# A change to a kernel

A Trainium2 kernel in raw Bass. Each change is traced through the code before it is run; then its result is given, and at the end why.

## The inputs

From the reference program:

~~~python
kernel_name = 'mk_hybrid_d1_jaxref_r8_9cba43'
~~~

The reference program's inputs, by name, type and shape:

~~~text
L0_attn_a_x: float32 [32, 256, 128]
L0_attn_a_Wq: float32 [128, 128]
L0_attn_a_Wk: float32 [128, 128]
L0_attn_a_Wv: float32 [128, 128]
L0_attn_a_Walpha: float32 [128, 16]
L0_attn_a_Wbeta: float32 [128, 16]
L0_attn_a_A_log: float32 [16]
L0_attn_a_dt_bias: float32 [16]
L0_attn_a_Wgate: float32 [128, 128]
L0_attn_a_Wout: float32 [128, 128]
L0_attn_a_rms_w: float32 [8]
L0_attn_b_W_qkv: float32 [128, 384]
L0_attn_b_W_q_lsr: float32 [16, 8, 32]
L0_attn_b_W_k_lsr: float32 [16, 8, 32]
L0_attn_b_lsr_core: float32 [16, 32]
L0_attn_b_W_o: float32 [128, 128]
L0_ffn_Wg: float32 [128, 8]
L0_ffn_W1: float32 [8, 128, 512]
L0_ffn_b1: float32 [8, 512]
L0_ffn_W2: float32 [8, 512, 128]
L0_ffn_b2: float32 [8, 128]
~~~

## The kernel

This version passes the check below. Parts that the changes do not touch are left out, as marked.

~~~python
import math
from contextlib import ExitStack
import concourse.bass as bass
from concourse import mybir
F32 = mybir.dt.float32
F16 = mybir.dt.float16
BF16 = mybir.dt.bfloat16
ALU = mybir.AluOpType
ACT = mybir.ActivationFunctionType
AX_X = mybir.AxisListType.X
P = 128
E = 128
H = 16
D = E // H
B = 32
T = 256
# ... lines 17 to 75 left out
def scan(nc, ctx, A, ident, head_ones, bank):
    with ExitStack() as tmp:
        def sb(name, shape, dt=F32):
            return tmp.enter_context(nc.sbuf_tensor(name, shape, dt))
        def sem(name):
            return ctx.enter_context(nc.semaphore(name))
# ... lines 82 to 84 left out
        one = sb("one", [P, 1])
# ... lines 86 to 466 left out
        def _(dve):
# ... lines 468 to 473 left out
            def prep(name, i, p):
# ... lines 475 to 482 left out
                def hl(x):
# ... lines 484 to 577 left out
            def chunk(i, p):
# ... lines 579 to 589 left out
                for t in range(TC):
# ... lines 591 to 599 left out
                    v.tensor_tensor(prod[p][:, t, :, 0:D].rearrange("p (h i) j -> p h i j", h=HL), hij(prev),
                                    kabS[p][:, 32 * t:32 * t + 32].rearrange("p (h j) -> p h j", h=HL).unsqueeze(2)
                                    .to_broadcast([P, HL, D, D]), ALU.mult).then_inc(chain, 1)
# ... lines 603 to 607 left out
                    v.tensor_tensor(hij(outer[:, :]),
                                    delta[:, :].rearrange("p (h i) -> p h i", h=HL).unsqueeze(3)
                                    .to_broadcast([P, HL, D, D]), kt, ALU.mult).then_inc(chain, 1)
# ... lines 611 to 620 left out
NX = 8
F = 512
FC = F // P
NT = B * T // P
BS = 256
BR = BS // P
NB = 2 * NT // BR + NX
NS = NB * BS
NA = NS // P
TQ = 8
AHEAD = 4
ROUND = 1.5 * 2.0 ** 23
CB = B * T // BS
SPLIT = 8.0
BODY = 4
HSPLIT = 4.0
class Experts:
    def __init__(self, sb, sem):
# ... lines 639 to 645 stand in the diff
        self.gates = [sb(f"gates{k}", [P, NT]) for k in range(2)]
        self.wgate = sb("w_router", [P, NX])
        self.b1 = sb("b1_cols", [P, NX, FC])
        self.b2 = sb("b2_rows", [P, NX, P])
        self.b2_parts = sb("b2_parts", [3, NX, P], F16)
        self.ones3 = sb("ones3", [3, P], F16)
        self.before = sb("before", [P, P], F16)
        self.all16 = sb("all16", [P, P], F16)
        self.expert_m8 = sb("expert_m8", [P, NX])
        self.block_row = sb("block_row", [P, NB])
# ... lines 656 to 658 left out
        self.slot_tile = sb("slot_tile", [P, NA], F16)
        self.nth = sb("nth", [P, 2 * NT])
        self.row = sb("row", [P, 1])
def setup_experts(nc, ctx, tmp, block, A, X, ident, bank):
    def sb(name, shape, dt=F32):
        return tmp.enter_context(nc.sbuf_tensor(name, shape, dt))
    def sem(name):
        return ctx.enter_context(nc.semaphore(name))
# ... lines 667 to 673 left out
    split, b2_kept, small_in, b2_in, high, low, masked, iotas, copied, turned = (
        sem(n) for n in ("b2_split", "b2_kept", "small_in", "b2_in", "high", "low", "masked", "iotas", "copied", "turned"))
    @block.sync
    def _(sp):
        sp.dma_start(X.wgate[:, :], A["Wg"]).then_inc(small_in, 16)
        sp.dma_start(biases[:, :], A["b1"].rearrange("e (c p) -> (e c) p", c=FC)).then_inc(small_in, 16)
# ... lines 680 to 683 left out
        for k in range(3):
            sp.wait_ge(split, 1 + 2 * k + 1)
            sp.dma_start(X.b2_parts[k:k + 1, :, :].rearrange("o e d -> o (e d)"), b2_part[k][:, :]).then_inc(b2_kept, 16)
        sp.wait_ge(b2_kept, 16 * 3)
    @block.tensor
    def _(pe):
        pe.wait_ge(small_in, 16 * 2)
        n = NX * FC
        nc.tensor.transpose(bank[5][:, 0:n], biases[:, :], ident[0:n, 0:n]).then_inc(turned, 1)
    @block.gpsimd
    def _(pool):
# ... lines 695 to 710 left out
    def _(act):
# ... lines 712 to 714 left out
        for k, w in enumerate((X.w1, X.w2)):
            act.wait_ge(raw_in[k], 16)
            nc.scalar.activation(w[0][:, :, :, :].rearrange("p e c d -> p (e c d)"),
                                 raw[k][:, :, :].rearrange("p e f -> p (e f)"), ACT.Copy,
                                 scale=2.0 ** SPLIT).then_inc(high, 1)
    @block.vector
    def _(dve):
# ... lines 722 to 751 left out
def ffn(nc, ctx, A, X, ident, bank, name, src):
    with ExitStack() as tmp:
        def sb(n, shape, dt=F32):
            return tmp.enter_context(nc.sbuf_tensor(f"{name}_{n}", shape, dt))
        def sem(n):
            return own.get(f"{name}_{n}")
# ... lines 758 to 770 left out
        ce = sb("ce", [P, NX + 1])
        cnt, nb, bend, bstart, adj = (sb(n, [P, NX]) for n in ("cnt", "nb", "bend", "bstart", "adj"))
        over = sb("over", [P, NX, CB])
        past = sb("past", [P, NB, NX])
        blk = sb("blk", [P, NB])
        pos, tile, col = (sb(n, [P, 2, NT]) for n in ("pos", "tile", "col"))
        isb = [sb(f"isb{p}", [P, TQ, P], F16) for p in range(2)]
        isa = [sb(f"isa{p}", [P, TQ, 2, NA], F16) for p in range(2)]
        found = sb("found", [P, 2, NA])
        one, inverse, trow, held, tid, second, token = (sb(n, [P, NA]) for n in (
            "one", "inverse", "trow", "held", "tid", "second", "token"))
        tokeni = sb("tokeni", [P, NA], mybir.dt.int32)
        blki = sb("blki", [P, NB], mybir.dt.int32)
        xs = [sb(f"xs{p}", [P, BR, P]) for p in range(AHEAD)]
        xh, xl = ([sb(f"{n}{p}", [P, BS], F16) for p in range(2)] for n in ("xh", "xl"))
        h32 = [sb(f"h32_{p}", [P, FC, BS]) for p in range(2)]
        hh, hl = ([sb(f"{n}{p}", [P, FC, BS], F16) for p in range(2)] for n in ("hh", "hl"))
        ys = [sb(f"ys{p}", [P, BR, P]) for p in range(AHEAD)]
# ... lines 789 to 799 left out
        fetched = X.fetched
# ... lines 801 to 805 left out
        R = {n: k + 1 for k, n in enumerate(ROUTE)}
# ... lines 807 to 829 left out
        def expert(eng, regs, half, p):
            return eng.snap(regs[AHEAD * half + p], min_val=0, max_val=NX - 1)
        def back_by(i, p, n):
            return (i, p - n) if p >= n else (i - 1, p - n + AHEAD)
        def on_by(i, p, n):
            return (i, p + n) if p + n < AHEAD else (i + 1, p + n - AHEAD)
        def within(i, p, n):
            return not isinstance(i, int) or AHEAD * i + p + n < NB
        def last_group(i, p):
            return isinstance(i, int) and i == NG // 2 - 1 and p == 1
        def early(x):
            return isinstance(x, int) and x < 2
# ... lines 842 to 861 left out
            def fetch(j):
                for r in range(BR):
                    pool.indirect_dma_start(xs[j % AHEAD][:, r, :], None, A["normed"], bass.IndirectOffsetOnAxis(
                        ap=tokeni[:, BR * j + r:BR * j + r + 1], axis=0)).then_inc(fetched[j % AHEAD], 16)
# ... lines 866 to 893 left out
            def step(i, p):
                if not last_group(i, p):
                    turn_tokens(*((i, 1) if p == 0 else (i + 1, 0)))
                logits_of(i, p)
# ... lines 898 to 916 left out
            def turn(i, p):
                j, b = AHEAD * i + p, p % 2
                pe.wait_ge(fetched[p], 32 * (i + 1))
                if not early(j):
                    pe.wait_ge(x_low, j - 1)
                for r in range(BR):
                    ins = nc.tensor.transpose(ps_x[b][:, P * r:P * r + P], xs[p][:, r, :], ident[:, :])
                ins.then_inc(xT_ps, 1)
# ... lines 925 to 951 left out
            def step(i, p, half):
                up(i, p, expert(pe, regs, half, p))
                if p == AHEAD - 2 and within(i, 0, AHEAD):
                    load_experts(pe, regs, 1 - half, i + 1)
                if within(i, p, 2):
                    turn(*on_by(i, p, 2))
                if not (isinstance(i, int) and AHEAD * i + p < 1):
                    ii, pp = back_by(i, p, 1)
                    down(ii, pp, expert(pe, regs, half if p >= 1 else 1 - half, pp))
# ... lines 961 to 963 left out
        def _(act):
# ... lines 965 to 981 left out
            def step(i, p):
                if not last_group(i, p):
                    norm(*((i, 1) if p == 0 else (i + 1, 0)))
                copy(i, p)
# ... lines 986 to 988 left out
            def rows(i, p):
                act.wait_ge(onehots, 2 * i + p + 1)
                nc.scalar.activation(isa[p][:, :, 1, :], isa[p][:, :, 0, :], ACT.Copy, scale=X.row[:, :]).then_inc(rowed, 1)
# ... lines 992 to 994 left out
            def high(i, p):
                j, b = AHEAD * i + p, p % 2
                act.wait_ge(xT_ps, j + 1)
                if not early(j):
                    act.wait_ge(h_ps, FC * (j - 1))
                nc.scalar.activation(xh[b][:, :], bank[b][:, 0:BS], ACT.Copy).then_inc(x_high, 1)
            def relu(i, p, e):
                j, b = AHEAD * i + p, p % 2
                if not early(j):
                    act.wait_ge(h_low, 2 * (j - 1))
                for c in range(FC):
                    act.wait_ge(h_ps, FC * j + c // 2 * 2 + 2)
                    nc.scalar.activation(h32[b][:, c, :], bank[2 + 2 * b + c // 2][:, BS * (c % 2):BS * (c % 2) + BS],
                                         ACT.Relu, bias=X.b1[:, bass.ds(e, 1), c],
                                         scale=2.0 ** (HSPLIT - SPLIT)).then_inc(h_relu, 1)
            def high_half(i, p):
                j, b = AHEAD * i + p, p % 2
                act.wait_ge(h_relu, FC * j + FC)
                if not early(j):
                    act.wait_ge(y_ps, j - 1)
                nc.scalar.activation(hh[b][:, 2:4, :], h32[b][:, 2:4, :], ACT.Copy).then_inc(h_high1, 1)
# ... lines 1016 to 1018 left out
            def step(i, p, half):
                relu(i, p, expert(act, regs, half, p))
                high_half(i, p)
                if within(i, p, 2):
                    high(*on_by(i, p, 2))
                if p == AHEAD - 1 and within(i, 0, AHEAD):
                    load_experts(act, regs, 1 - half, i + 1)
            quads(act, step)
        @block.vector
        def _(dve):
# ... lines 1029 to 1057 left out
            def step(i, p):
                if not last_group(i, p):
                    measure(*((i, 1) if p == 0 else (i + 1, 0)))
                normalise(i, p)
                if not early(2 * i + p):
                    keep(i - 1, p)
# ... lines 1064 to 1067 left out
            def did(n, ins):
                ins.then_inc(route, 1)
                dve.wait_ge(route, R[n])
# ... lines 1071 to 1098 left out
            did("cnt", v.tensor_tensor(cnt[:, :], ce[:, 1:NX + 1], ce[:, 0:NX], ALU.subtract))
            did("over", v.tensor_tensor(over[:, :, :], cnt[:, :].unsqueeze(2).to_broadcast([P, NX, CB]),
                                        X.slot_row[:, :].unsqueeze(1).to_broadcast([P, NX, CB]), ALU.is_gt))
            did("nb", v.tensor_reduce(nb[:, :], over[:, :, :], AX_X, ALU.add))
            did("bend", v.tensor_tensor_scan(bend[:, :], X.onesrow[:, 0:NX], nb[:, :], 0.0, ALU.mult, ALU.add))
            did("bstart", v.tensor_tensor(bstart[:, :], bend[:, :], nb[:, :], ALU.subtract))
            did("adj", v.scalar_tensor_tensor(adj[:, :], bstart[:, :], float(BS), ce[:, 0:NX], ALU.mult, ALU.subtract))
# ... lines 1106 to 1127 left out
            did("blk", v.tensor_reduce(blk[:, :], past[:, :, :], AX_X, ALU.add))
            did("blki", v.tensor_scalar(blki[:, :], blk[:, :], NX - 1.0, None, ALU.min))
# ... lines 1130 to 1132 left out
            did("w2", v.tensor_tensor(g2[:, :], ex[:, :], g1[:, :], ALU.mult))
            dve.wait_ge(counted, 2 * NT // TQ)
            did("sums_kept", v.tensor_copy(found[:, :, :].rearrange("p a n -> p (a n)"), bank[5][:, 0:2 * NA]))
            n = found[:, 0, :]
            did("one", v.tensor_scalar(one[:, :], n, 1.0, None, ALU.max))
# ... lines 1138 to 1141 left out
            did("held", v.tensor_scalar(held[:, :], n, 0.5, None, ALU.is_gt))
# ... lines 1143 to 1147 left out
            did("token", v.tensor_copy(tokeni[:, :], token[:, :]))
            did("posi", v.tensor_copy(X.posi[:, :, :], pos[:, :, :]))
            regs = expert_registers(dve)
            def x_lo(i, p):
                j, b = AHEAD * i + p, p % 2
                dve.wait_ge(x_high, j + 1)
                v.tensor_tensor(xl[b][:, :], bank[b][:, 0:BS], xh[b][:, :], ALU.subtract).then_inc(x_low, 1)
            def h_split(i, p, c):
                j, b = AHEAD * i + p, p % 2
                if c == 0:
                    dve.wait_ge(h_relu, FC * j + 2)
                    if not early(j):
                        dve.wait_ge(y_ps, j - 1)
                    v.tensor_copy(hh[b][:, 0:2, :], h32[b][:, 0:2, :]).then_inc(h_high0, 1)
                    dve.wait_ge(h_high0, j + 1)
                else:
                    dve.wait_ge(h_high1, j + 1)
                v.tensor_tensor(hl[b][:, 2 * c:2 * c + 2, :], h32[b][:, 2 * c:2 * c + 2, :], hh[b][:, 2 * c:2 * c + 2, :],
                                ALU.subtract).then_inc(h_low, 1)
            def rows(i, p, e):
                j, b = AHEAD * i + p, p % 2
                dve.wait_ge(y_ps, j + 1)
                if not (isinstance(j, int) and j < AHEAD):
                    dve.wait_ge(kept[p], 16 * i)
                v.scalar_tensor_tensor(ys[p][:, :, :], bank[6 + b][:, 0:BS].rearrange("p (r d) -> p r d", d=P),
                                       2.0 ** (-HSPLIT - SPLIT), X.b2[:, bass.ds(e, 1), :].to_broadcast([P, BR, P]),
                                       ALU.mult, ALU.add).then_inc(ys_s, 1)
# ... lines 1175 to 1177 left out
            def step(i, p, half):
# ... lines 1179 to 1184 left out
                h_split(i, p, 1)
                if not (isinstance(j, int) and j < 1):
                    ii, pp = back_by(i, p, 1)
                    rows(ii, pp, expert(dve, regs, half if p >= 1 else 1 - half, pp))
            quads(dve, step)
# ... lines 1190 to 1200 stand in the diff
              "tile0", "tile1", "tile", "col", "past", "blk", "beyond", "place", "twin", "twin_pair", "more", "kept_pair", "pair_of",
              "past_first", "lo_of", "ramp_of", "start_of", "hi_done", "lo_done",
              "sums_kept", "one", "inverse", "row0", "row1", "row", "held", "id0", "id", "id_held", "empty", "firsts_kept", "moved", "moved_sum", "firsts_all", "filled",
              "token0", "token"]
def ffn_pairs(nc, ctx, A, X, ident, bank, name, dst):
    with ExitStack() as tmp:
        def sb(n, shape, dt=F32):
            return tmp.enter_context(nc.sbuf_tensor(f"{name}_{n}", shape, dt))
        def sem(n):
            return own.get(f"{name}_{n}")
# ... lines 1211 to 1225 left out
        ones_all = sb("ones_all", [P, NP2 * NT])
        pair_row = sb("pair_row", [P, NP2])
        pair_iota = sb("pair_iota", [P, NP2 + NBP], mybir.dt.int32)
        block_row = sb("block_row", [P, NBP])
        first_of = sb("first_of", [P, NX - 2])
        ce = sb("ce", [P, NP2 + 1])
        cnt, nb, bend, bstart, adj = (sb(n, [P, NP2]) for n in ("cnt", "nb", "bend", "bstart", "adj"))
        past = sb("past", [P, NBP, NP2])
        past_first = sb("past_first", [P, NBP, NX - 2])
        place, more = (sb(n, [P, SPARE]) for n in ("place", "more"))
        twin, moved = (sb(n, [P, SPARE, SPARE]) for n in ("twin", "moved"))
        first_row = sb("first_row", [P, NBP])
        blk, beyond, lo_of, ramp_of, start_of = (
            sb(n, [P, NBP]) for n in ("blk", "beyond", "lo_of", "ramp_of", "start_of"))
# ... lines 1240 to 1261 stand in the diff
        x_part = [sem(f"x_part{k}") for k in range(8)]
        x_in = sem("x_in")
        xn_kept = [sem(f"xn_kept{p}") for p in range(2)]
        fetched, scattered = X.row_fetched, X.row_scattered
        xt = A["rows"][:, 0:E]
        normt = A["rows"][:, E:2 * E].rearrange("(g q p) e -> g p q e", q=Q, p=P)
        gatet = A["rows"][:, 2 * E:2 * E + 2].rearrange("(t p) k -> p t k", p=P)
        outt = dst.rearrange("b t e -> (b t) e")
        NG = NT // Q
        block = tmp.enter_context(nc.Block())
        R = {n: k + 1 for k, n in enumerate(PAIR_ROUTE)}
        def pairs(eng, count, step):
            for p in range(2):
                step(0, p)
            with eng.Fori(1, count // 2 - 1) as i:
                for p in range(2):
# ... lines 1278 to 1310 stand in the diff
            return isinstance(x, int) and x < 2
        @block.sync
        def _(sp):
# ... lines 1314 to 1318 left out
                sp.wait_ge(x_part[k], 16)
                sp.sem_inc(x_in, NG // parts)
# ... lines 1321 to 1327 stand in the diff
            pool.memset(eps[:, :], LN_EPS).then_inc(eps_set, 1)
            pool.memset(ce[:, 0:1], 0.0).then_inc(eps_set, 1)
            pool.memset(ones_all[:, :], 1.0).then_inc(eps_set, 1)
            pool.iota(pair_iota[:, 0:NP2], pattern=[[1, NP2]], base=0, channel_multiplier=0).then_inc(eps_set, 1)
            pool.iota(pair_iota[:, NP2:], pattern=[[1, NBP]], base=0, channel_multiplier=0).then_inc(eps_set, 1)
# ... lines 1333 to 1354 stand in the diff
                g = 2 * i + p
                pe.wait_ge(xnr, g + 1)
                if not early(g):
# ... lines 1358 to 1371 left out
            def step(i, p):
                if not last_group(i, p):
                    turn_tokens(*((i, 1) if p == 0 else (i + 1, 0)))
                logits_of(i, p)
# ... lines 1376 to 1380 left out
            for k in range(NP2 // SB):
                mk = mask[:, SB * k:SB * k + SB, :].rearrange("p e t -> p (e t)")
                nc.tensor.matmul(bank[4 + k][:, 0:SB * NT], X.before[:, :], mk, start=True, stop=True).then_inc(sums, 1)
            def find(i, p):
# ... lines 1385 to 1450 stand in the diff
            act.wait_ge(eps_set, 5 + len(FIRST_OF))
            def norm(i, p):
                g = 2 * i + p
                act.wait_ge(aggr, g + 1)
                nc.scalar.activation(lnv[p][:, :], mv[p][:, :, 1], ACT.Ln, bias=eps[:, :]).then_inc(rstd_s, 1)
                act.wait_ge(rstd_s, 2 * g + 1)
                nc.scalar.activation(rstd[p][:, :], lnv[p][:, :], ACT.Exp, scale=-0.5).then_inc(rstd_s, 1)
            def copy(i, p):
# ... lines 1459 to 1462 left out
                nc.scalar.activation(xT[p][:, :], bank[6 * p][:, :], ACT.Copy).then_inc(xTr, 1)
# ... lines 1464 to 1466 left out
            def step(i, p):
                if not last_group(i, p):
                    norm(*((i, 1) if p == 0 else (i + 1, 0)))
                copy(i, p)
# ... lines 1471 to 1473 left out
            def rows(i, p):
                act.wait_ge(onehots, 2 * i + p + 1)
                nc.scalar.activation(isa[p][:, :, 1, :], isa[p][:, :, 0, :], ACT.Copy, scale=X.row[:, :]).then_inc(rowed, 1)
            pairs(act, NT // TQ, rows)
# ... lines 1478 to 1505 stand in the diff
            quads(act, step)
        @block.vector
        def _(dve):
# ... lines 1509 to 1532 left out
            def keep(i, p):
                g = 2 * i + p
                dve.wait_ge(logits, g + 1)
                v.tensor_copy(L[:, bass.ds(g * Q, Q), :].rearrange("p q e -> p (q e)"), bank[1 + p][:, 0:NX * Q]).then_inc(L_cp, 1)
            v.tensor_copy(pair_row[:, :], pair_iota[:, 0:NP2]).then_inc(stats_seen, 1)
            v.tensor_copy(block_row[:, :], pair_iota[:, NP2:]).then_inc(stats_seen, 1)
            measure(0, 0)
            def step(i, p):
                if not last_group(i, p):
                    measure(*((i, 1) if p == 0 else (i + 1, 0)))
                normalise(i, p)
                if not early(2 * i + p):
                    keep(i - 1, p)
# ... lines 1546 to 1550 left out
            def did(n, ins):
                ins.then_inc(route, 1)
                dve.wait_ge(route, R[n])
# ... lines 1554 to 1577 left out
            did("w2", v.tensor_tensor(g2[:, :], ex[:, :], g1[:, :], ALU.mult))
# ... lines 1579 to 1584 left out
            dve.wait_ge(sums, NP2 // SB)
            for k in range(NP2 // SB):
                ins = v.tensor_copy(tot[:, SB * k:SB * k + SB, :].rearrange(flat), bank[k][:, 0:SB * NT])
            did("tot", ins)
            did("cum", v.tensor_tensor_scan(cum[:, :, :].rearrange(flat), ones_all[:, :], tot[:, :, :].rearrange(flat),
                                            0.0, ALU.mult, ALU.add))
# ... lines 1591 to 1602 stand in the diff
                                      tot[:, SB * k:SB * k + SB, :].rearrange(flat), ALU.add)
            did("base", ins)
            did("slot", v.tensor_tensor(base[:, :, :], base[:, :, :], adj[:, :].unsqueeze(2).to_broadcast([P, NP2, NT]), ALU.add))
# ... lines 1606 to 1611 left out
            def onehot(i, p):
                u = 2 * i + p
                if not early(u):
                    dve.wait_ge(counted, u - 1)
# ... lines 1616 to 1622 stand in the diff
            did("past", v.tensor_tensor(past[:, :, :], block_row[:, :].unsqueeze(2).to_broadcast([P, NBP, NP2]),
# ... lines 1624 to 1637 stand in the diff
            did("ramp_of", v.tensor_scalar(ramp_of[:, :], lo_of[:, :], -0.5, NX - 1.5, ALU.mult, ALU.add))
            did("start_of", v.tensor_tensor(start_of[:, :], lo_of[:, :], ramp_of[:, :], ALU.mult))
# ... lines 1640 to 1646 stand in the diff
            did("row0", v.tensor_tensor(trow[:, :], found[:, 1, :], inverse[:, :], ALU.mult))
            did("row1", v.tensor_scalar(trow[:, :], trow[:, :], ROUND, None, ALU.add))
            did("row", v.tensor_scalar(trow[:, :], trow[:, :], -ROUND, None, ALU.add))
            did("held", v.tensor_scalar(held[:, :], n, 0.5, None, ALU.is_gt))
            did("id0", v.tensor_scalar(tid[:, :], n, float(P), -float(P), ALU.mult, ALU.add))
            did("id", v.tensor_tensor(tid[:, :], tid[:, :], trow[:, :], ALU.add))
            did("id_held", v.tensor_tensor(tid[:, :], tid[:, :], held[:, :], ALU.mult))
            did("empty", v.tensor_scalar(empty[:, :], n, 0.5, None, ALU.is_lt))
            dve.wait_ge(firsts, 1)
            did("firsts_kept", v.tensor_copy(first_row[:, :], bank[1][:, 0:NBP]))
# ... lines 1657 to 1700 stand in the diff
ROW = 32
AS = 4.0
# ... lines 1703 to 1706 left out
        self.wq = [sb(f"wq_{n}", [P, HG, P], F16) for n in "hl"]
        self.wk = [sb(f"wk_{n}", [P, HG, P], F16) for n in "hl"]
        self.wv = [sb(f"wv_{n}", [P, P], F16) for n in "hl"]
# ... lines 1710 to 1717 left out
def setup_attention(nc, ctx, tmp, block, A, X, ident, head_ones, bank):
    def sb(name, shape, dt=F32):
        return tmp.enter_context(nc.sbuf_tensor(name, shape, dt))
    def sem(name):
        return ctx.enter_context(nc.semaphore(name))
# ... lines 1723 to 1725 left out
    core = sb("core", [P, DL])
# ... lines 1727 to 1732 left out
    rows = sb("rows", [P, P])
# ... lines 1734 to 1737 left out
    def _(sp):
# ... lines 1739 to 1745 left out
    def _(pool):
# ... lines 1747 to 1757 left out
    def _(pe):
# ... lines 1759 to 1767 left out
    def _(dve):
# ... lines 1769 to 1771 left out
        def did(ins):
            ins.then_inc(steps, 1)
            n[0] += 1
            dve.wait_ge(steps, n[0])
# ... lines 1776 to 1826 left out
def attention(nc, ctx, A, X, experts, ident, bank, src, mid, dst):
    with ExitStack() as tmp:
        def sb(n, shape, dt=F32):
            return tmp.enter_context(nc.sbuf_tensor(f"att_{n}", shape, dt))
        def sem(n):
            return own.get(f"att_{n}")
# ... lines 1833 to 1842 left out
        xh, xl = ([sb(f"{n}{p}", [P, T], F16) for p in range(2)] for n in ("xh", "xl"))
# ... lines 1844 to 1869 left out
        ps_s, ps_st, ps_y, ps_x = bank[0:2], bank[2:4], bank[4:6], bank[6:8]
# ... lines 1871 to 2376 left out
        def sb(name, shape, dt=F32):
            return ctx.enter_context(nc.sbuf_tensor(name, shape, dt))
        def sem(name):
            return ctx.enter_context(nc.semaphore(name))
        bank = [ctx.enter_context(nc.psum_tensor(f"bank{k}", [P, 512], F32)) for k in range(8)]
        ident = sb("ident", [P, P])
# ... lines 2383 to 2400 left out
def kernel(**inputs):
# ... lines 2402 to 2405 left out
    arrays, A = {}, {}
    for name, long_name in INPUTS.items():
        a = np.ascontiguousarray(inputs[long_name])
        arrays[f"in_{name}"] = a
        A[name] = nc.dram_tensor(f"in_{name}", a.shape, mybir.dt.from_np(a.dtype), kind="ExternalInput").ap()
    for name in ("x1", "x2"):
        A[name] = nc.dram_tensor(name, (B, T, E), F32).ap()
    A["normed"] = nc.dram_tensor("normed", (B * T, E), F32).ap()
    A["rows"] = nc.dram_tensor("token_rows", (B * T, RW), F32).ap()
    A["slots"] = nc.dram_tensor("slots", (NS, E), F32).ap()
    A["out"] = nc.dram_tensor("out", (B, T, E), F32, kind="ExternalOutput").ap()
# ... lines 2417 to 2419 left out
~~~

## The check

Each version is built for the chip and then run in the instruction-level simulator with its race detector on. The run must end, and the outputs must be finite and agree with the reference within bounds. A version can fail by a data race, a semaphore race, a deadlock, NaN or inf, wrong values, a read of memory that it has not written, or a refusal by the build. The simulator fills memory that was never written with NaN and refuses most reads of bytes that still belong to an earlier tile.

## Change 1, to the kernel above

~~~diff
--- before.py
+++ after.py
@@ -639,7 +639,7 @@
         self.w1 = [sb(f"w1_{n}", [P, NX, FC, P], F16) for n in "hl"]
         self.w2 = [sb(f"w2_{n}", [P, NX, FC, P], F16) for n in "hl"]
         self.fetched = [sem(f"fetched{g}") for g in range(AHEAD)]
-        self.row_fetched = [sem(f"row_fetched{g}") for g in range(2 * AHEAD)]
+        self.row_fetched = [sem(f"row_fetched{g}") for g in range(AHEAD)]
         self.row_scattered = [sem(f"row_scattered{g}") for g in range(AHEAD)]
         self.gathered = [sem(f"gathered{g}") for g in range(2)]
         self.posi = sb("posi", [P, 2, NT], mybir.dt.int32)
@@ -1190,11 +1190,14 @@
             rows(NB // AHEAD - 1, AHEAD - 1, expert(dve, regs, (NB // AHEAD - 1) % 2, AHEAD - 1))
     own.release()
 NP2 = NX * (NX - 1) // 2
-NBP = 96
+NBP = 60
+NHS = 2 * NBP
+NAP = BR * NBP
 RW = 2 * E + 2
 FIRST_OF = [a * (2 * NX - 1 - a) // 2 for a in range(1, NX - 1)]
 SB = 7
-SPARE = NBP - NT
+FULL = B * T // BS
+SPARE = NBP - FULL
 PAIR_ROUTE = ["m1", "eq1", "cand1", "i1", "O1", "L2", "m2", "eq2", "cand2", "i2", "d", "lo", "hi", "ramp", "start", "pair",
               "mask", "den", "w1", "w2", "swap", "gap", "turned", "g_lo", "g_hi",
               "tot", "cum", "excl", "cend", "cnt", "nb0", "nb1", "nb", "bend", "bstart", "adj", "base", "slot", "p", "pos",
@@ -1240,22 +1243,22 @@
         blki = sb("blki", [P, NBP, 2], mybir.dt.int32)
         pos, tile, col = (sb(n, [P, NT]) for n in ("pos", "tile", "col"))
         isb = [sb(f"isb{p}", [P, TQ, P], F16) for p in range(2)]
-        isa = [sb(f"isa{p}", [P, TQ, 2, NBP], F16) for p in range(2)]
-        found = sb("found", [P, 2, NBP])
-        one, inverse, trow, held, tid, empty, filled, token = (sb(n, [P, NBP]) for n in (
+        isa = [sb(f"isa{p}", [P, TQ, 2, NAP], F16) for p in range(2)]
+        found = sb("found", [P, 2, NAP])
+        one, inverse, trow, held, tid, empty, filled, token = (sb(n, [P, NAP]) for n in (
             "one", "inverse", "trow", "held", "tid", "empty", "filled", "token"))
-        tokeni = sb("tokeni", [P, NBP], mybir.dt.int32)
-        xs = [sb(f"xs{p}", [P, RW]) for p in range(2 * AHEAD)]
-        xh, xl = ([sb(f"{n}{p}", [P, P], F16) for p in range(2)] for n in ("xh", "xl"))
-        h32 = [[sb(f"h32_{p}{k}", [P, FC, P]) for k in range(2)] for p in range(2)]
-        hh, hl = ([[sb(f"{n}{p}{k}", [P, FC, P], F16) for k in range(2)] for p in range(2)] for n in ("hh", "hl"))
-        half_out = [sb(f"half_out{p}", [P, P]) for p in range(2)]
-        ys = [sb(f"ys{p}", [P, P]) for p in range(AHEAD)]
+        tokeni = sb("tokeni", [P, NAP], mybir.dt.int32)
+        xs = [sb(f"xs{p}", [P, BR, RW]) for p in range(AHEAD)]
+        xh, xl = ([sb(f"{n}{p}", [P, BS], F16) for p in range(2)] for n in ("xh", "xl"))
+        h32 = [sb(f"h32_{k}", [P, FC, BS]) for k in range(2)]
+        hh, hl = ([sb(f"{n}{k}", [P, FC, BS], F16) for k in range(2)] for n in ("hh", "hl"))
+        half_out = sb("half_out", [P, BR, P])
+        ys = [sb(f"ys{p}", [P, BR, P]) for p in range(AHEAD)]
         (eps_set, aggr, rstd_s, xnr, xTp, xTr, logits, L_cp, route, ex_s, sums, firsts, gates_kept,
-         xT_ps, x_high, x_low, h_ps, h_relu, h_high, h_low, y_ps, y_half, ys_s) = (
+         xT_ps, x_high, x_low, h_ps, h_relu, h_high0, h_high1, h_low, y_ps, y_read) = (
             sem(n) for n in ("eps_set", "aggregated", "rstd", "normed", "xT_in_psum", "xT_ready", "logits", "logits_kept",
                              "route", "exps", "sums", "firsts", "gates_kept", "block_xT", "x_high", "x_low", "h_in_psum",
-                             "h_relu", "h_high", "h_low", "y_in_psum", "y_half", "ys_ready"))
+                             "h_relu", "h_high0", "h_high1", "h_low", "y_in_psum", "y_read"))
         onehots, rowed, counted = (sem(n) for n in ("onehots", "rowed", "counted"))
         stats = sem("stats")
         stats_seen = sem("stats_seen")
@@ -1278,33 +1281,31 @@
                     step(i, p)
             for p in range(2):
                 step(count // 2 - 1, p)
-        NQD = NBP // AHEAD
-        LOOPS = (NQD - 4) // BODY
         def quads(eng, step):
-            for i in range(2):
-                for p in range(AHEAD):
-                    step(i, p, i % 2, i // 2)
-            with eng.Fori(0, LOOPS) as body:
+            for p in range(AHEAD):
+                step(0, p, 0, 0)
+            with eng.Fori(0, (NHS // AHEAD - 2) // BODY) as body:
                 for u in range(BODY):
                     for p in range(AHEAD):
-                        step(body * BODY + (2 + u), p, u % 2, body * (BODY // 2) + (1 + u // 2))
-            for i in range(NQD - 2, NQD):
-                for p in range(AHEAD):
-                    step(i, p, i % 2, i // 2)
+                        step(body * BODY + (1 + u), p, (1 + u) % 2, body * (BODY // 2) + (1 + u) // 2)
+            for p in range(AHEAD):
+                step(NHS // AHEAD - 1, p, 1, NHS // AHEAD // 2 - 1)
         def expert_registers(eng):
-            return [eng.alloc_register(f"{name}_expert{k}") for k in range(4 * AHEAD)]
+            return [eng.alloc_register(f"{name}_expert{k}") for k in range(2 * AHEAD)]
         def load_experts(eng, regs, half, i):
-            j = AHEAD * i
-            at = blki[0:1, j:j + AHEAD, :] if isinstance(j, int) else blki[0:1, bass.ds(j, AHEAD), :]
-            eng.reg_load(regs[2 * AHEAD * half:2 * AHEAD * half + 2 * AHEAD], at.rearrange("o j k -> o (j k)"))
-        def expert(eng, regs, half, p, k):
-            return eng.snap(regs[2 * AHEAD * half + 2 * p + k], min_val=0, max_val=NX - 1)
+            j = AHEAD // 2 * i
+            at = blki[0:1, j:j + AHEAD // 2, :] if isinstance(j, int) else blki[0:1, bass.ds(j, AHEAD // 2), :]
+            eng.reg_load(regs[AHEAD * half:AHEAD * half + AHEAD], at.rearrange("o j k -> o (j k)"))
+        def expert(eng, regs, half, p):
+            return eng.snap(regs[AHEAD * half + p], min_val=0, max_val=NX - 1)
         def back_by(i, p, half, oct, n):
             return (i, p - n, half, oct) if p >= n else (i - 1, p - n + AHEAD, 1 - half, oct - 1 if half == 0 else oct)
         def on_by(i, p, half, oct, n):
             return (i, p + n, half, oct) if p + n < AHEAD else (i + 1, p + n - AHEAD, 1 - half, oct + 1 if half == 1 else oct)
         def within(i, p, n):
-            return not isinstance(i, int) or AHEAD * i + p + n < NBP
+            return not isinstance(i, int) or AHEAD * i + p + n < NHS
+        def block_of(i, p):
+            return AHEAD // 2 * i + p // 2
         def last_group(i, p):
             return isinstance(i, int) and i == NG // 2 - 1 and p == 1
         def early(x):
@@ -1321,7 +1322,7 @@
             sp.wait_ge(route, R["g_hi"])
             sp.dma_start(gatet, gates[:, :, :]).then_inc(gates_kept, 16)
             for k in range(AHEAD):
-                sp.wait_ge(scattered[k], 16 * (NBP // AHEAD))
+                sp.wait_ge(scattered[k], 16 * BR * (NBP // AHEAD))
             sp.wait_ge(gates_kept, 16)
         @block.gpsimd
         def _(pool):
@@ -1333,22 +1334,26 @@
             for k, n in enumerate(FIRST_OF):
                 pool.memset(first_of[:, k:k + 1], float(n)).then_inc(eps_set, 1)
             def fetch(j):
-                pool.indirect_dma_start(xs[j % (2 * AHEAD)][:, :], None, A["rows"], bass.IndirectOffsetOnAxis(
-                    ap=tokeni[:, j:j + 1], axis=0)).then_inc(fetched[j % (2 * AHEAD)], 16)
-            def put(j):
-                pool.wait_ge(ys_s, j + 1)
-                pool.indirect_dma_start(outt, bass.IndirectOffsetOnAxis(ap=tokeni[:, j:j + 1], axis=0),
-                                        ys[j % AHEAD][:, :], None).then_inc(scattered[j % AHEAD], 16)
+                for r in range(BR):
+                    pool.indirect_dma_start(xs[j % AHEAD][:, r, :], None, A["rows"], bass.IndirectOffsetOnAxis(
+                        ap=tokeni[:, BR * j + r:BR * j + r + 1], axis=0)).then_inc(fetched[j % AHEAD], 16)
+            def put(j, r):
+                if r:
+                    pool.wait_ge(scattered[j % AHEAD], 16 * (BR * (j // AHEAD) + r))
+                pool.indirect_dma_start(outt, bass.IndirectOffsetOnAxis(ap=tokeni[:, BR * j + r:BR * j + r + 1], axis=0),
+                                        ys[j % AHEAD][:, r, :], None).then_inc(scattered[j % AHEAD], 16)
             for p in range(2):
                 pool.wait_ge(xn_kept[p], 16 * (NG // 2))
             pool.wait_ge(gates_kept, 16)
             pool.wait_ge(route, R["token"])
-            for j in range(2 * AHEAD - 2):
+            for j in range(AHEAD):
                 fetch(j)
-            for j in range(2, NBP + 2):
-                put(j - 2)
-                if j + 2 * AHEAD - 4 < NBP:
-                    fetch(j + 2 * AHEAD - 4)
+            for j in range(NBP):
+                pool.wait_ge(y_read, 2 * j + 2)
+                put(j, 0)
+                if j + AHEAD < NBP:
+                    fetch(j + AHEAD)
+                put(j, 1)
         @block.tensor
         def _(pe):
             def turn_tokens(i, p):
@@ -1385,66 +1390,67 @@
                 u = 2 * i + p
                 pe.wait_ge(rowed, u + 1)
                 for q in range(TQ):
-                    ins = nc.tensor.matmul(bank[0][:, 0:2 * NBP], isb[p][:, q, :], isa[p][:, q, :, :].rearrange("p a n -> p (a n)"),
+                    ins = nc.tensor.matmul(bank[0][:, 0:2 * NAP], isb[p][:, q, :], isa[p][:, q, :, :].rearrange("p a n -> p (a n)"),
                                            start=(isinstance(u, int) and u == 0 and q == 0),
                                            stop=(isinstance(u, int) and u == NT // TQ - 1 and q == TQ - 1))
                 ins.then_inc(counted, 1)
             pairs(pe, NT // TQ, find)
             pe.wait_ge(route, R["id_held"])
-            nc.tensor.matmul(bank[1][:, 0:NBP], ones_all[0:1, 0:P], tid[0:1, :], start=True, stop=True).then_inc(firsts, 1)
+            nc.tensor.matmul(bank[1][:, 0:NBP], ones_all[0:1, 0:P], tid[0:1, 0:NAP:BR], start=True, stop=True).then_inc(firsts, 1)
             pe.wait_ge(route, R["filled"])
             ps_x = bank[0:2]
             ps_h = [bank[2:4], bank[4:6]]
             ps_y = bank[6:8]
             regs = expert_registers(pe)
             def turn(i, p, half, oct):
-                j, b = AHEAD * i + p, p % 2
-                pe.wait_ge(fetched[AHEAD * half + p], 16 * (oct + 1))
+                j, b = block_of(i, p), p // 2
+                pe.wait_ge(fetched[2 * half + b], 16 * BR * (oct + 1))
                 if not early(j):
                     pe.wait_ge(x_low, j - 1)
-                nc.tensor.transpose(ps_x[b][:, 0:P], xs[AHEAD * half + p][:, E:2 * E], ident[:, :]).then_inc(xT_ps, 1)
-            def up(i, p, k, e):
-                j, b = AHEAD * i + p, p % 2
+                for r in range(BR):
+                    ins = nc.tensor.transpose(ps_x[b][:, P * r:P * r + P], xs[2 * half + b][:, r, E:2 * E], ident[:, :])
+                ins.then_inc(xT_ps, 1)
+            def up(i, p, e):
+                s, j, b, k = AHEAD * i + p, block_of(i, p), p // 2, p % 2
                 if k == 0:
                     pe.wait_ge(x_low, j + 1)
-                if not early(j):
-                    pe.wait_ge(h_relu, 2 * (j - 2) + k + 1)
+                if not early(s):
+                    pe.wait_ge(h_relu, FC * (s - 1))
                 for c in range(FC):
+                    o = ps_h[k][c // 2][:, BS * (c % 2):BS * (c % 2) + BS]
                     for n, (w, x) in enumerate(((0, xh), (0, xl), (1, xh))):
-                        ins = nc.tensor.matmul(ps_h[b][k][:, P * c:P * c + P],
-                                               X.w1[w][:, bass.ds(e, 1), c, :].rearrange("p o d -> p (o d)"), x[b][:, :],
+                        ins = nc.tensor.matmul(o, X.w1[w][:, bass.ds(e, 1), c, :].rearrange("p o d -> p (o d)"), x[b][:, :],
                                                start=(n == 0), stop=(n == 2))
-                ins.then_inc(h_ps, 1)
-            def down(i, p, k, e):
-                j, b = AHEAD * i + p, p % 2
-                if k == 0 and not early(j):
-                    pe.wait_ge(ys_s, j - 1)
-                pe.wait_ge(h_low, 2 * j + k + 1)
-                o = ps_y[b][:, P * k:P * k + P]
-                nc.tensor.matmul(o, X.ones3[0:3, :], X.b2_parts[0:3, bass.ds(e, 1), :].rearrange("p o d -> p (o d)"),
-                                 start=True, stop=False)
-                for c in range(FC):
-                    for n, (w, h) in enumerate(((0, hh), (0, hl), (1, hh))):
-                        ins = nc.tensor.matmul(o, h[b][k][:, c, :], X.w2[w][:, bass.ds(e, 1), c, :].rearrange("p o d -> p (o d)"),
-                                               start=False, stop=(c == FC - 1 and n == 2))
+                    ins.then_inc(h_ps, 1)
+            def down(i, p, e):
+                s, k = AHEAD * i + p, p % 2
+                if not early(s):
+                    pe.wait_ge(y_read, s - 1)
+                for r in range(BR):
+                    o = ps_y[k][:, P * r:P * r + P]
+                    nc.tensor.matmul(o, X.ones3[0:3, :], X.b2_parts[0:3, bass.ds(e, 1), :].rearrange("p o d -> p (o d)"),
+                                     start=True, stop=False)
+                    for c in range(FC):
+                        if r == 0 and c % 2 == 0:
+                            pe.wait_ge(h_low, 2 * s + c // 2 + 1)
+                        for n, (w, h) in enumerate(((0, hh), (0, hl), (1, hh))):
+                            ins = nc.tensor.matmul(o, h[k][:, c, P * r:P * r + P],
+                                                   X.w2[w][:, bass.ds(e, 1), c, :].rearrange("p o d -> p (o d)"),
+                                                   start=False, stop=(c == FC - 1 and n == 2))
                 ins.then_inc(y_ps, 1)
             load_experts(pe, regs, 0, 0)
             turn(0, 0, 0, 0)
-            turn(0, 1, 0, 0)
             def step(i, p, half, oct):
-                for k in range(2):
-                    up(i, p, k, expert(pe, regs, half, p, k))
+                up(i, p, expert(pe, regs, half, p))
                 if p == AHEAD - 2 and within(i, 0, AHEAD):
                     load_experts(pe, regs, 1 - half, i + 1)
-                if within(i, p, 2):
+                if p % 2 == 0 and within(i, p, 2):
                     turn(*on_by(i, p, half, oct, 2))
                 if not (isinstance(i, int) and AHEAD * i + p < 1):
-                    ii, pp, before_half, _ = back_by(i, p, half, oct, 1)
-                    for k in range(2):
-                        down(ii, pp, k, expert(pe, regs, before_half, pp, k))
+                    ii, pp, other, _ = back_by(i, p, half, oct, 1)
+                    down(ii, pp, expert(pe, regs, other, pp))
             quads(pe, step)
-            for k in range(2):
-                down(NQD - 1, AHEAD - 1, k, expert(pe, regs, (NQD - 1) % 2, AHEAD - 1, k))
+            down(NHS // AHEAD - 1, AHEAD - 1, expert(pe, regs, 1, AHEAD - 1))
         @block.scalar
         def _(act):
             nc.scalar.preload_act_table_set("natural_log_exp_and_others")
@@ -1478,28 +1484,32 @@
             act.wait_ge(route, R["filled"])
             regs = expert_registers(act)
             def high(i, p):
-                j, b = AHEAD * i + p, p % 2
+                j, b = block_of(i, p), p // 2
                 act.wait_ge(xT_ps, j + 1)
                 if not early(j):
-                    act.wait_ge(h_ps, 2 * (j - 1))
-                nc.scalar.activation(xh[b][:, :], bank[b][:, 0:P], ACT.Copy).then_inc(x_high, 1)
-            def relu(i, p, k, e):
-                j, b = AHEAD * i + p, p % 2
-                if not early(j):
-                    act.wait_ge(h_low, 2 * (j - 2) + k + 1)
-                act.wait_ge(h_ps, 2 * j + k + 1)
+                    act.wait_ge(h_ps, 2 * FC * (j - 1))
+                nc.scalar.activation(xh[b][:, :], bank[b][:, 0:BS], ACT.Copy).then_inc(x_high, 1)
+            def relu(i, p, e):
+                s, k = AHEAD * i + p, p % 2
+                if not early(s):
+                    act.wait_ge(h_low, 2 * (s - 1))
                 for c in range(FC):
-                    ins = nc.scalar.activation(h32[b][k][:, c, :], bank[2 + 2 * b + k][:, P * c:P * c + P],
-                                               ACT.Relu, bias=X.b1[:, bass.ds(e, 1), c],
-                                               scale=2.0 ** (HSPLIT - SPLIT))
-                ins.then_inc(h_relu, 1)
+                    act.wait_ge(h_ps, FC * s + c // 2 * 2 + 2)
+                    nc.scalar.activation(h32[k][:, c, :], bank[2 + 2 * k + c // 2][:, BS * (c % 2):BS * (c % 2) + BS],
+                                         ACT.Relu, bias=X.b1[:, bass.ds(e, 1), c],
+                                         scale=2.0 ** (HSPLIT - SPLIT)).then_inc(h_relu, 1)
+            def high_half(i, p):
+                s, k = AHEAD * i + p, p % 2
+                act.wait_ge(h_relu, FC * s + FC)
+                if not early(s):
+                    act.wait_ge(y_ps, s - 1)
+                nc.scalar.activation(hh[k][:, 2:4, :], h32[k][:, 2:4, :], ACT.Copy).then_inc(h_high1, 1)
             load_experts(act, regs, 0, 0)
             high(0, 0)
-            high(0, 1)
             def step(i, p, half, oct):
-                relu(i, p, 0, expert(act, regs, half, p, 0))
-                relu(i, p, 1, expert(act, regs, half, p, 1))
-                if within(i, p, 2):
+                relu(i, p, expert(act, regs, half, p))
+                high_half(i, p)
+                if p % 2 == 0 and within(i, p, 2):
                     high(*on_by(i, p, half, oct, 2)[0:2])
                 if p == AHEAD - 1 and within(i, 0, AHEAD):
                     load_experts(act, regs, 1 - half, i + 1)
@@ -1591,12 +1601,12 @@
             did("excl", v.tensor_tensor(tot[:, :, :], cum[:, :, :], tot[:, :, :], ALU.subtract))
             did("cend", v.tensor_copy(ce[:, 1:NP2 + 1], cum[:, :, NT - 1]))
             did("cnt", v.tensor_tensor(cnt[:, :], ce[:, 1:NP2 + 1], ce[:, 0:NP2], ALU.subtract))
-            did("nb0", v.tensor_scalar(nb[:, :], cnt[:, :], 1.0 / P, (P - 1) / (2.0 * P), ALU.mult, ALU.add))
+            did("nb0", v.tensor_scalar(nb[:, :], cnt[:, :], 1.0 / BS, (BS - 1) / (2.0 * BS), ALU.mult, ALU.add))
             did("nb1", v.tensor_scalar(nb[:, :], nb[:, :], ROUND, None, ALU.add))
             did("nb", v.tensor_scalar(nb[:, :], nb[:, :], -ROUND, None, ALU.add))
             did("bend", v.tensor_tensor_scan(bend[:, :], ones_all[:, 0:NP2], nb[:, :], 0.0, ALU.mult, ALU.add))
             did("bstart", v.tensor_tensor(bstart[:, :], bend[:, :], nb[:, :], ALU.subtract))
-            did("adj", v.scalar_tensor_tensor(adj[:, :], bstart[:, :], float(P), ce[:, 0:NP2], ALU.mult, ALU.subtract))
+            did("adj", v.scalar_tensor_tensor(adj[:, :], bstart[:, :], float(BS), ce[:, 0:NP2], ALU.mult, ALU.subtract))
             dve.wait_ge(sums, 2 * (NP2 // SB))
             for k in range(NP2 // SB):
                 ins = v.tensor_tensor(base[:, SB * k:SB * k + SB, :].rearrange(flat), bank[4 + k][:, 0:SB * NT],
@@ -1616,7 +1626,7 @@
                 for q in range(TQ):
                     at = bass.ds(u * TQ + q, 1)
                     v.tensor_scalar(isb[p][:, q, :], X.slot_col[:, :], col[:, at], None, ALU.is_equal)
-                    ins = v.tensor_scalar(isa[p][:, q, 0, :], X.slot_tile[:, 0:NBP], tile[:, at], X.nth[:, at],
+                    ins = v.tensor_scalar(isa[p][:, q, 0, :], X.slot_tile[:, 0:NAP], tile[:, at], X.nth[:, at],
                                           ALU.is_equal, ALU.mult)
                 ins.then_inc(onehots, 1)
             pairs(dve, NT // TQ, onehot)
@@ -1624,14 +1634,14 @@
                                         bend[:, :].unsqueeze(1).to_broadcast([P, NBP, NP2]), ALU.is_ge))
             did("blk", v.tensor_reduce(blk[:, :], past[:, :, :], AX_X, ALU.add))
             did("beyond", v.tensor_scalar(beyond[:, :], blk[:, :], NP2 - 0.5, None, ALU.is_gt))
-            did("place", v.tensor_scalar(place[:, :], block_row[:, NT:], bend[:, NP2 - 1:], None, ALU.subtract))
+            did("place", v.tensor_scalar(place[:, :], block_row[:, FULL:], bend[:, NP2 - 1:], None, ALU.subtract))
             did("twin", v.tensor_tensor(twin[:, :, :], place[:, :].unsqueeze(2).to_broadcast([P, SPARE, SPARE]),
                                         block_row[:, 0:SPARE].unsqueeze(1).to_broadcast([P, SPARE, SPARE]), ALU.is_equal))
             did("twin_pair", v.tensor_tensor(moved[:, :, :], twin[:, :, :],
                                              blk[:, 0:SPARE].unsqueeze(1).to_broadcast([P, SPARE, SPARE]), ALU.mult))
             did("more", v.tensor_reduce(more[:, :], moved[:, :, :], AX_X, ALU.add))
             did("kept_pair", v.scalar_tensor_tensor(blk[:, :], beyond[:, :], -float(NP2), blk[:, :], ALU.mult, ALU.add))
-            did("pair_of", v.tensor_tensor(blk[:, NT:], blk[:, NT:], more[:, :], ALU.add))
+            did("pair_of", v.tensor_tensor(blk[:, FULL:], blk[:, FULL:], more[:, :], ALU.add))
             did("past_first", v.tensor_tensor(past_first[:, :, :], blk[:, :].unsqueeze(2).to_broadcast([P, NBP, NX - 2]),
                                          first_of[:, :].unsqueeze(1).to_broadcast([P, NBP, NX - 2]), ALU.is_ge))
             did("lo_of", v.tensor_reduce(lo_of[:, :], past_first[:, :, :], AX_X, ALU.add))
@@ -1640,7 +1650,7 @@
             did("hi_done", v.scalar_tensor_tensor(blki[:, :, 1], blk[:, :], 1.0, start_of[:, :], ALU.add, ALU.subtract))
             did("lo_done", v.tensor_copy(blki[:, :, 0], lo_of[:, :]))
             dve.wait_ge(counted, NT // TQ)
-            did("sums_kept", v.tensor_copy(found[:, :, :].rearrange("p a n -> p (a n)"), bank[0][:, 0:2 * NBP]))
+            did("sums_kept", v.tensor_copy(found[:, :, :].rearrange("p a n -> p (a n)"), bank[0][:, 0:2 * NAP]))
             n = found[:, 0, :]
             did("one", v.tensor_scalar(one[:, :], n, 1.0, None, ALU.max))
             did("inverse", v.reciprocal(inverse[:, :], one[:, :]))
@@ -1657,44 +1667,51 @@
             did("moved", v.tensor_tensor(moved[:, :, :], twin[:, :, :],
                                          first_row[:, 0:SPARE].unsqueeze(1).to_broadcast([P, SPARE, SPARE]), ALU.mult))
             did("moved_sum", v.tensor_reduce(more[:, :], moved[:, :, :], AX_X, ALU.add))
-            did("firsts_all", v.tensor_tensor(first_row[:, NT:], first_row[:, NT:], more[:, :], ALU.add))
-            did("filled", v.tensor_tensor(filled[:, :], empty[:, :], first_row[:, :], ALU.mult))
+            did("firsts_all", v.tensor_tensor(first_row[:, FULL:], first_row[:, FULL:], more[:, :], ALU.add))
+            did("filled", v.tensor_tensor(filled[:, :].rearrange("p (j r) -> p j r", r=BR), empty[:, :].rearrange("p (j r) -> p j r", r=BR),
+                                          first_row[:, :].unsqueeze(2).to_broadcast([P, NBP, BR]), ALU.mult))
             did("token0", v.tensor_tensor(token[:, :], tid[:, :], filled[:, :], ALU.add))
             did("token", v.tensor_copy(tokeni[:, :], token[:, :]))
             def x_lo(i, p):
-                j, b = AHEAD * i + p, p % 2
+                j, b = block_of(i, p), p // 2
                 dve.wait_ge(x_high, j + 1)
-                v.tensor_tensor(xl[b][:, :], bank[b][:, 0:P], xh[b][:, :], ALU.subtract).then_inc(x_low, 1)
-            def h_split(i, p, k):
-                j, b = AHEAD * i + p, p % 2
-                dve.wait_ge(h_relu, 2 * j + k + 1)
-                if not early(j):
-                    dve.wait_ge(y_ps, 2 * (j - 2) + k + 1)
-                v.tensor_copy(hh[b][k][:, :, :], h32[b][k][:, :, :]).then_inc(h_high, 1)
-                dve.wait_ge(h_high, 2 * j + k + 1)
-                v.tensor_tensor(hl[b][k][:, :, :], h32[b][k][:, :, :], hh[b][k][:, :, :], ALU.subtract).then_inc(h_low, 1)
-            def rows(i, p, half):
-                j, b = AHEAD * i + p, p % 2
-                x = xs[AHEAD * half + p]
-                dve.wait_ge(y_ps, 2 * j + 2)
-                v.scalar_tensor_tensor(half_out[b][:, :], bank[6 + b][:, 0:P], x[:, 2 * E:2 * E + 1], x[:, 0:E],
-                                       ALU.mult, ALU.add).then_inc(y_half, 1)
-                dve.wait_ge(y_half, j + 1)
-                if not (isinstance(j, int) and j < AHEAD):
-                    dve.wait_ge(scattered[p], 16 * i)
-                v.scalar_tensor_tensor(ys[p][:, :], bank[6 + b][:, P:2 * P], x[:, 2 * E + 1:2 * E + 2], half_out[b][:, :],
-                                       ALU.mult, ALU.add).then_inc(ys_s, 1)
+                v.tensor_tensor(xl[b][:, :], bank[b][:, 0:BS], xh[b][:, :], ALU.subtract).then_inc(x_low, 1)
+            def h_split(i, p, c):
+                s, k = AHEAD * i + p, p % 2
+                if c == 0:
+                    dve.wait_ge(h_relu, FC * s + 2)
+                    if not early(s):
+                        dve.wait_ge(y_ps, s - 1)
+                    v.tensor_copy(hh[k][:, 0:2, :], h32[k][:, 0:2, :]).then_inc(h_high0, 1)
+                    dve.wait_ge(h_high0, s + 1)
+                else:
+                    dve.wait_ge(h_high1, s + 1)
+                v.tensor_tensor(hl[k][:, 2 * c:2 * c + 2, :], h32[k][:, 2 * c:2 * c + 2, :], hh[k][:, 2 * c:2 * c + 2, :],
+                                ALU.subtract).then_inc(h_low, 1)
+            def rows(i, p, half, oct):
+                s, k = AHEAD * i + p, p % 2
+                n = 2 * half + p // 2
+                dve.wait_ge(y_ps, s + 1)
+                if k == 1:
+                    dve.wait_ge(y_read, s)
+                    if not (isinstance(s, int) and s < 2 * AHEAD):
+                        dve.wait_ge(scattered[n], 16 * BR * oct)
+                for r in range(BR):
+                    x = xs[n][:, r, :]
+                    ins = v.scalar_tensor_tensor(ys[n][:, r, :] if k else half_out[:, r, :], bank[6 + k][:, P * r:P * r + P],
+                                                 x[:, 2 * E + k:2 * E + k + 1], half_out[:, r, :] if k else x[:, 0:E],
+                                                 ALU.mult, ALU.add)
+                ins.then_inc(y_read, 1)
             x_lo(0, 0)
-            x_lo(0, 1)
             def step(i, p, half, oct):
+                if p % 2 == 1 and within(i, p, 1):
+                    x_lo(*on_by(i, p, half, oct, 1)[0:2])
                 h_split(i, p, 0)
-                if within(i, p, 2):
-                    x_lo(*on_by(i, p, half, oct, 2)[0:2])
                 h_split(i, p, 1)
                 if not (isinstance(i, int) and AHEAD * i + p < 1):
-                    rows(*back_by(i, p, half, oct, 1)[0:3])
+                    rows(*back_by(i, p, half, oct, 1))
             quads(dve, step)
-            rows(NQD - 1, AHEAD - 1, (NQD - 1) % 2)
+            rows(NHS // AHEAD - 1, AHEAD - 1, 1, NHS // AHEAD // 2 - 1)
     own.release()
 DL = 32
 TB = T // P
~~~

### Trace

1. Hunks in order.
- a. `row_fetched` drops from 8 semaphores to 4.
- b. NBP=60, NHS=120, NAP=120, FULL=32, SPARE=28.
- c. `isa`, `found`, `tokeni` and kin are NAP wide; `xs` is 4×[P,2,258]; `xh/xl` [P,256]; `h32/hh/hl` 2×[P,4,256]; `half_out`, `ys` [P,2,128]. New semaphores `h_high0/1`, `y_read`; `h_high`, `y_half`, `ys_s` go.
- d. `quads` walks sub-steps s=4i+p; 8 registers; `block_of`.
- e. Final `scattered` wait times BR.
- f. Pool: two gathers and two scatters per block.
- g. PE: `find` 240 wide in bank 0, `firsts` strided; `turn/up/down` on banks 0-1, 2-5, 6-7.
- h. ACT: `high`, `relu`, `high_half`.
- i. Routing with BS, FULL, NAP.
- j. DVE: `x_lo`, `h_split`, `rows`.

2. Loop counts (d). NHS//AHEAD=30 and `Fori(0, 28//4=7)` gives i=1..28, with i=0 and i=29 static. `half=(1+u)%2` equals i%2; `oct=2*body+(1+u)//2` equals i//2 (i=4: body 0, u=3, oct 2). The tail passes half 1, oct 14. Block j=2i+p//2; j%4=2*half+p//2, j//4=oct. All 120 sub-steps are covered.

3. Do the blocks fit (b, i)? 8192 tokens in 28 pairs need at most 32+28=60 blocks and at least 32, so idle blocks lie in `FULL:`, SPARE=28 wide; `place` is at most 27. `nb0`: cnt/256+255/512 rounds to 0 for cnt 0, 1 for cnt 1 (257/512) and 256 (1.498), 2 for 257. Slots reach 15359, tile 119. `slot_tile` is NA wide: NB=2·64/2+8=72, NA=144≥120. `found` takes 240 columns, under 512. `tid[0:1, 0:NAP:BR]` picks 60 tiles 2j, matching `bank[1][:, 0:NBP]`; it is a step along the partition. `filled` spreads `first_row[j]` over tiles 2j and 2j+1, so an empty slot gets a token of the block's own pair. The lines computing `tile` and `col` are left out.

4. Expert registers. `load_experts(…, i)` reads `blki` blocks 2i, 2i+1 as (j k), four values; entry p is block p//2, expert p%2, matching `k=p%2` and gate column `2*E+k`. On PE the load into half 1-half comes at p=2; the last use of that half is `down` of (i-1,3) at p=0. At i=29 `within(29,0,4)` tests 120<120 and skips; i=28 loads blocks 58, 59.

5. `fetched`. Each `fetch` adds 32. `turn` waits `16*BR*(oct+1)`: block 0 needs 32, block 5 needs 64 on slot 1, block 59 needs 480 on slot 3. Can a later fetch fill the count? `fetch(j+4)` follows `pool.wait_ge(y_read, 2*j+2)`, which is downstream of `turn(j)`, so the waited value is the total issued. Whether `ffn` also uses `row_fetched` is not printed; its printed line uses `X.fetched`.

6. Overwriting `xs[j%4]`. Readers are `turn(j)` and `rows` at s=2j and 2j+1. `y_read` reaches 2j+2 on the last instruction of `rows(2j+1)`. DVE reads `xs` with no wait on `fetched`; the chain fetched, `xT_ps`, `x_high`, `x_low`, `h_ps`, `h_relu`, `h_low`, `y_ps` carries the order. The r=0 instruction carries no increment of its own; the Trainium skill, "PSUM — Partial Sum Buffer", states the VectorE queue is strict FIFO, and the order rests on that plus the r=1 increment.

7. `scattered` and `ys`. `put(j,1)` waits `16*(2*(j//4)+1)`: j=0 16, j=4 48, j=59 464. Is 48 ambiguous at j=4? Slot 0 holds block 0's 32 and `put(4,0)`. `put(4,0)` follows `y_read>=10`, and `rows(9)` waited `scattered[0]>=32` (s=9≥8, oct 1), so 32 had fully landed and 48 means `put(4,0)` is complete. That DVE wait also guards the `ys[0]` rewrite. For s=1,3,5,7 each slot is fresh. SP's final value is 16·2·15=480 per slot, equal to 15 blocks of 32.

8. Repeated rows of `outt`. Padding repeats the block's first token, possibly in both tiles; the wait in step 7 orders r=1 after r=0. An idle block repeats the first token of block `place`≤27, and successive idle blocks take different sources. Idle block j≥32 with source j−bend≤j−32: both puts of the source precede it through the same-slot `scattered` waits and the `y_read` chain. For a source on another slot, `rows` of later blocks waited that slot long before, in DVE order. Repeats inside one scatter carry the same token through the same experts, so whichever lands is right.

9. Banks 0-1 and `xh/xl`. b=j%2. `turn(j)` waits `x_low>=j-1`, which is `x_lo(j-2)`, itself after `high(j-2)`. `high(j)` waits `h_ps>=8(j-1)`, the last up of block j-2; `x_lo(j)` inherits that through `x_high>=j+1`, so ACT and DVE never share the bank. First use: `turn(0)` follows `R["filled"]`, after `sums_kept` and `firsts_kept`.

10. Banks 2-5. `up(s)` adds 4 to `h_ps` and waits `h_relu>=4(s-1)`, all of `relu(s-2)`. `relu` c=0,1 wait 4s+2, c=2,3 wait 4s+4, so each bank is finished before ACT reads it. Two groups share a bank, but c=0 ends before c=1 starts; per the same PSUM page `first_mm` clears bits, not data. `relu` waits `h_low>=2(s-1)`, both subtracts of s-2, which follow `h_high0` and `h_high1`. Writers of `hh/hl[k]` wait `y_ps>=s-1`; the c=1 subtract inherits it through `h_high1`.

11. Banks 6-7 and `half_out`. `down(s)` waits `y_read>=s-1` (`rows(s-2)`) and `h_low` 2s+1, 2s+2. Groups r=0 and r=1 run in sequence on disjoint columns. The read of `half_out` at odd s waits `y_read>=s`, the write at s-1. Does the write at even s overtake the read at s-1? `rows(s)` waits `y_ps>=s+1`; `down(s)` waited only `rows(s-2)`, so that chain does not order it. Both are DVE instructions, a write after a read; between them `h_split` of s+1 increments `h_high0` and waits for it, which covers the read. Four `h_split` and `x_lo` instructions, with self-waits, lie between. Operands: one PSUM input, an fp32 pointer scalar, SBUF in1 from partition 0.

12. Deadlock? PE runs up(0), turn(1), up(1), down(0), up(2). ACT runs relu(0), high_half(0), high(1), relu(1). DVE runs h_split(0), x_lo(1), h_split(1), rows(0). `high_half(2)` needs down(0), issued before up(2). `up(2)` needs `x_low>=2`, from x_lo(1) after high(1). `turn(4)` at step 6 needs fetch(4), needing rows(1) at DVE step 2. `rows(9)` needs put(0,1), needing only put(0,0). Tail: s=118 skips turn; `x_lo(59)` runs at s=117; `y_read` ends at 120=2·59+2. No cycle forms.

13. Space. `h32`, `hh/hl` and `xs` keep their totals; `isa` grows 1.5 KiB, `xh/xl` 1 KiB, `ys` 2 KiB, while `past` and `twin` shrink.

14. Weighing. No count mismatch, cycle or unwritten read was found. The riskiest new accesses are the paired scatters, closed by `pool.wait_ge(scattered[j % AHEAD], 16 * (BR * (j // AHEAD) + r))`, and the `half_out` rewrite, resting on the `h_high0` self-wait. The version is expected to pass.

Verdict before the run: it passes the check (chance of passing: 77 in 100).

### Result

The version passed the check. It also gave the right result on a Trainium2 chip.

## Why change 1 passed

A near version failed with a data race:

~~~text
RaceCondition: Single-core race (core 0)
WRITE(out) without proper synchronization with prior op WRITE(out) that updates row_scattered1 to 16, but this WRITE only waited on row_scattered1 >= 0. Both are SDMA packets (numbered per (queue, engine) ring, over the whole run, in the order their producers registered them): prior is packets on SWDGE queue 0 (qPoolDynamic) engines 0,5,6,7,8,9,10,11,12,13,14,15 (#286 on engine 0); current is packets on SWDGE queue 0 (qPoolDynamic) engines 0,1,2,3,4,5,6,7,8,9,10,11,12,13,14,15 (#287 on engine 0): the two DMAs spray these bytes over their engines differently (or the simulator does not know whic [cut]
[cut]
~~~

From that version to this one:

~~~diff
--- before.py
+++ after.py
@@ -1338,8 +1338,9 @@
                     pool.indirect_dma_start(xs[j % AHEAD][:, r, :], None, A["rows"], bass.IndirectOffsetOnAxis(
                         ap=tokeni[:, BR * j + r:BR * j + r + 1], axis=0)).then_inc(fetched[j % AHEAD], 16)
-            def put(j):
-                for r in range(BR):
-                    pool.indirect_dma_start(outt, bass.IndirectOffsetOnAxis(ap=tokeni[:, BR * j + r:BR * j + r + 1], axis=0),
-                                            ys[j % AHEAD][:, r, :], None).then_inc(scattered[j % AHEAD], 16)
+            def put(j, r):
+                if r:
+                    pool.wait_ge(scattered[j % AHEAD], 16 * (BR * (j // AHEAD) + r))
+                pool.indirect_dma_start(outt, bass.IndirectOffsetOnAxis(ap=tokeni[:, BR * j + r:BR * j + r + 1], axis=0),
+                                        ys[j % AHEAD][:, r, :], None).then_inc(scattered[j % AHEAD], 16)
             for p in range(2):
                 pool.wait_ge(xn_kept[p], 16 * (NG // 2))
@@ -1350,7 +1351,8 @@
             for j in range(NBP):
                 pool.wait_ge(y_read, 2 * j + 2)
+                put(j, 0)
                 if j + AHEAD < NBP:
                     fetch(j + AHEAD)
-                put(j)
+                put(j, 1)
         @block.tensor
         def _(pe):
~~~

A block now spans two tiles, so it takes two scatters into `outt`. The `filled` line broadcasts `first_row` over both tiles: an empty slot in either tile is given the block's first token, which tile 0 also holds in its first slot. A block that is not full therefore names one row of `out` in both scatters.

The near version issued both in `for r in range(BR)` with nothing between them. Its message names two writes of `out` on the Pool queue, consecutive on engine 0 (#286, #287): the prior one brings `row_scattered1` to 16, the later waited only for `>= 0`. In the printed code, the scatter that brings slot 1 to 16 is r=0 of block 1, and the next DMA that the near version issues on that queue is r=1 of the same block.

The rule comes from the Trainium skill, "DMA: Bandwidth & Descriptors": sharing a queue does not order the writes of two DMAs; a wait on the full completion count does. The line `pool.wait_ge(scattered[j % AHEAD], 16 * (BR * (j // AHEAD) + r))` supplies it: 16 for j=1, 48 for j=5. At j=5 the count is unambiguous, because `put(5, 0)` follows `y_read >= 12`, and `rows` at s=11 waited for `scattered[1] >= 32`. Before the change a block had one scatter, so this pair did not exist.

The trace in hindsight. The forecast was right. Steps 7 and 8 decided it: padding repeats a token across both tiles, and the `scattered` wait orders r=1 after r=0; the values 16, 48, 464 and 480 recount correctly. Step 3 rested on left-out lines for `tile` and `col`, step 5 on `ffn` not using `row_fetched` in its left-out lines, and step 8 gave no counts for an idle block whose source lies on another slot. The run settles, for these inputs, that the race detector accepts the `half_out` rewrite (step 11) and the r=0 read of `xs` (step 6) without a wait on the reading instruction itself: the first has VectorE order and the `h_high0` self-wait between, and the second has VectorE order and the increment on the r=1 instruction.

To carry over. When one indirect scatter is split into several and padding indices can repeat a destination row across them, check that each later scatter waits for the earlier one's full semaphore count, and that no other DMA in flight can fill that count.
